# A change to a kernel

A Trainium2 kernel in raw Bass. Each change is traced through the code before it is run; then its result is given, and at the end why.

## The inputs

From the reference program:

~~~python
kernel_name = 'mk_adaln_d1_jaxref_r4_2e6611'
~~~

The reference program's inputs, by name, type and shape:

~~~text
L0_attn_x: float32 [16, 512, 256]
L0_attn_qkv_w: float32 [768, 256]
L0_attn_qkv_b: float32 [768]
L0_attn_proj_w: float32 [256, 256]
L0_attn_proj_b: float32 [256]
L0_ffn_gate_kernel: float32 [256, 16]
L0_ffn_gate_bias: float32 [16]
L0_ffn_w_gate: float32 [16, 256, 128]
L0_ffn_w_up: float32 [16, 256, 128]
L0_ffn_w_down: float32 [16, 128, 256]
L0_ffn_sw_gate: float32 [256, 256]
L0_ffn_sw_up: float32 [256, 256]
L0_ffn_sw_down: float32 [256, 256]
L0_c: float32 [16, 256]
L0_wmod: float32 [256, 1536]
~~~

## The kernel

This version passes the check below. Parts that the changes do not touch are left out, as marked.

~~~python
from contextlib import ExitStack
import numpy as np
import concourse.bass as bass
from concourse import mybir
F32 = mybir.dt.float32
F32R = mybir.dt.float32r
BF16 = mybir.dt.bfloat16
ALU = mybir.AluOpType
ACT = mybir.ActivationFunctionType
AX = mybir.AxisListType
P = 128
NB, N, C = 16, 512, 256
H, HD = 16, 16
HALF = HD // 2
E, M = 16, 128
SLOTS = E + 2
TT = N // P
CT = C // P
Q4 = H // 4
LN_EPS = 1e-5
TOPK_EPS = 1e-20
ROUTE_SCALE = 2.5
GATE_MIN = 0.25
SM_SCALE = float(HD) ** -0.5
CONST_DMAS = 11
SENTINEL = -3.0e38
Q_PART = (0, 0, 1, 1, 0, 2)
K_PART = (0, 1, 0, 1, 2, 0)
GROUPS = len(Q_PART)
ROWS = GROUPS * HD
SHIFT_ROWS = 2
SA, CA, GA, GPB, SB, CB, GB = range(0, 14, 2)
MODS = 14
PAIRS = H * TT // 2
RING = PAIRS + 2
TILES = H * TT
GRP = TILES // 4
LN_STEPS = 3 * TT + 1
ROPE_STEPS = 12
PART_STEPS = 8
NORM_STEPS = 4
RT_STEPS = 32
STACK_DMAS = 2 * 2 * GROUPS
SHARED = SLOTS - E
MAX_SLOTS = range(1, 8)
EXP_GROUPS = {8: 4, 9: 3, 10: 3, 11: 3, 12: 3}
FOLDED = 2
FOLD_SLOTS = MAX_SLOTS[:-1]
ROWS_SLOT = MAX_SLOTS[-1] + 1
FOLD_STEPS = 5
LOAD_X = 3
LN1_STATS, LN1_ROWS, LN1_TURN, LN1_SPLIT = 9, 10, 11, 12
TAIL = 13
VW = HD + 1
def build(nc, x, cT, wmod, wqkv, qkb, vb, pw, pb, gk, gb, wffn, cosT, sinT, ident_in, tri_in, out):
    ctx = ExitStack()
    with ctx:
        def sb(name, shape, dt=F32):
            return ctx.enter_context(nc.sbuf_tensor(name, shape, dt))
        def sem(name):
            return ctx.enter_context(nc.semaphore(name))
# ... lines 62 to 70 left out
        ident = sb("ident", [P, P])
# ... lines 72 to 91 left out
        hf = sb("hf", [P, CT, N])
# ... lines 93 to 106 left out
        cd = nc.dram_tensor("combine_rows", [E, N], F32, kind="Internal").ap()
        S4 = ctx.enter_context(nc.psum_tensor("S4", [P, 4, N], F32))
        S = [S4[:, i, :] for i in range(4)]
        G = ctx.enter_context(nc.psum_tensor("G", [P, N], F32))
        U = ctx.enter_context(nc.psum_tensor("U", [P, N], F32))
        Y = [ctx.enter_context(nc.psum_tensor(f"Y{i}", [P, N], F32)) for i in range(2)]
        O = S[3]
# ... lines 114 to 136 left out
        rs_ = cut(5, 4 * TT)
# ... lines 138 to 148 left out
        def upper(ap):
            return ap.bitcast(BF16)[:, 1::2]
# ... lines 151 to 162 left out
        s_ht1, s_ht2 = sem("s_ht1"), sem("s_ht2")
        s_he1, s_he2 = sem("s_he1"), sem("s_he2")
# ... lines 165 to 175 left out
        s_rd = sem("s_rd")
# ... lines 177 to 185 left out
        s_at = sem("s_at")
        s_rs = sem("s_rs")
        s_lg = sem("s_lg")
        s_la = sem("s_la")
        s_rt = sem("s_rt")
        s_ct = sem("s_ct")
        s_ce = sem("s_ce")
# ... lines 193 to 202 left out
        s_yt = sem("s_yt")
        s_ya = sem("s_ya")
        s_out = sem("s_out")
        s_x2 = sem("s_x2")
        def later(b):
            return not isinstance(b, int) or b > 0
# ... lines 209 to 231 left out
        ring_act, ring_dve = by_act.count(True), by_act.count(False)
        steps_of_folds = FOLD_STEPS * len(FOLD_SLOTS)
        def maxima_of(e):
            own = [item for item in ring_of[e] if item not in folded.get(e, [])]
            return own[0:2] + [("fold", e - 1)] * (e - 1 in folded) + own[2:]
# ... lines 237 to 251 left out
        def _(sp):
# ... lines 253 to 260 left out
            def shift_rows(b, half):
                sp.wait_ge(s_rd, ring_dve * b + nth[ring_at[("rows", half)]])
                for part in range(SHIFT_ROWS):
                    dst = qs[ROWS + part:ROWS + part + 1, half * 8:half * 8 + 8, :] \
                        .rearrange("o h n -> o (h n)").rearrange("o (r q) -> o r q", q=P)
                    sp.dma_start(dst, mT[:, half, part, :]).then_inc(s_mrow[half], 16)
# ... lines 267 to 289 left out
            def store(f):
                sp.wait_ge(s_ya, 2 * f + 4)
                sp.nop(nofuse=True)
                sp.dma_start(out_t[f], x2[:, :, :]).then_inc(s_out, 16)
# ... lines 294 to 313 left out
            def iteration(b, first=False, last=False):
                f = b - 1
                for e in range(0 if first else 1, SLOTS):
                    if e == rows_slot[0] + 1:
                        shift_rows(b, 0)
                    if e == rows_slot[1] + 1:
                        shift_rows(b, 1)
                    if first:
                        if e >= 2:
                            sp.wait_ge(s_wlo, 2 * (e - 1))
                        sp.dma_start(stage[e % 2][:, 0:768], wffn[e]).then_inc(s_stage[e % 2], 16)
                    elif 3 <= e + 1 < E:
                        load_cb(f, e + 1)
                    if e == LOAD_X and not last:
                        load_x_ln(b, first)
                    if e == LN1_TURN:
                        load_x_res(b, last)
                    if e == TAIL and not last:
                        stack(b + 1, 0)
                    if e == TAIL + 2 and not last:
                        stack(b + 1, 1)
                combine_rows(b)
                if not first:
                    store(f)
                keep_residual(b, first)
# ... lines 339 to 341 left out
            for dst, src in ((c_raw.rearrange("p (c b) -> p c b", c=CT), cT.rearrange("(c p) b -> p c b", p=P)),
# ... lines 343 to 347 left out
                             (qkb_s[:, :], qkb), (pb_s[:, :], pb), (pw_s[:, :, :], pw)):
                sp.dma_start(dst, src).then_inc(s_const, 16)
            stack(0, 0)
            stack(0, 1)
# ... lines 352 to 372 left out
            def in_low(f, e):
                pool.wait_ge(s_ih, SLOTS * f + e + 1)
                if e or later(f):
                    pool.wait_ge(s_dn, SLOTS * f + e)
                pool.tensor_tensor(in_lo[:, :], ff[:, e % 2, :], in_hi[:, :].bitcast(F32),
                                   ALU.subtract).then_inc(s_fp, 1)
            def remainders(n, t, which):
                for r in range(2):
                    k = PART_STEPS * n + 4 * t + 2 * which + r
                    pool.wait_ge(s_pa, k + 1)
                    dst = rope_a[r] if which == 0 else parts[t][:, 2, r, :]
                    pool.tensor_tensor(dst, rope_a[r], parts[t][:, which, r, :], ALU.subtract).then_inc(s_pp, 1)
            def rstd(n, s_ln, ve, r, s_r):
                pool.wait_ge(s_ln, LN_STEPS * n + 2 * TT + 1)
                pool.tensor_tensor(r[:, :], ve[:, :], mhalf[:, :], ALU.pow).then_inc(s_r, 1)
            def h_low(b):
                for c in range(CT):
                    pool.wait_ge(s_hh2, 2 * b + c + 1)
                    pool.tensor_tensor(h_lo[:, c, :], hf[:, c, :], h_hi[:, c, :].bitcast(F32),
                                       ALU.subtract).then_inc(s_hs2, 1)
# ... lines 393 to 401 left out
            def iteration(b, first=False, last=False):
                f = b - 1
                for e in range(0 if first else 1, SLOTS):
                    if first:
                        weights_lo(e)
                    if e == SLOTS - 1:
                        h_low(b)
                    if not first:
                        combine(f, e)
                    if not last:
                        if e == LN1_ROWS:
                            rstd(b + 1, s_ln1, ve1, rstd1, s_rstd1)
                        if e == TAIL:
                            remainders(b + 1, 0, 0)
                        if e == TAIL + 2:
                            remainders(b + 1, 1, 1)
                    if not first:
                        in_low(f, e)
                    if not last:
                        if e == TAIL:
                            remainders(b + 1, 0, 1)
                        if e == TAIL + 1:
                            remainders(b + 1, 1, 0)
                    if e == TAIL + 1:
                        rstd(b, s_ln2, ve2, rstd2, s_rstd2)
                combine(b, 0)
                in_low(b, 0)
# ... lines 429 to 441 left out
        def _(act):
            def mod(b, k):
                return modB[:, bass.ds(b * MODS + k, 1)]
            def gate_tanh(f, e):
                act.wait_ge(s_g, SLOTS * f + e + 1)
                if e >= 2 or later(f):
                    act.wait_ge(s_fp, 2 * SLOTS * f + 2 * e - 2)
                act.activation(ff[:, e % 2, :], G[:, :], ACT.Tanh, scale=0.5).then_inc(s_th, 1)
            def in_high(f, e):
                act.wait_ge(s_fd, 2 * SLOTS * f + 2 * e + 2)
                if e or later(f):
                    act.wait_ge(s_dn, SLOTS * f + e)
                act.activation(in_hi[:, :], ff[:, e % 2, :], ACT.Copy).then_inc(s_ih, 1)
            def copy_pair(b, e, j):
                slot = FOLD_SLOTS.index(e)
                i = ring_at[folded[e][j]]
                act.wait_ge(s_smx, RING * b + i + 1)
                if slot >= 2:
                    act.wait_ge(s_fo, steps_of_folds * b + FOLD_STEPS * (slot - 2) + 1)
                lo = 0 if i % 2 == 0 else 2
                act.activation(tiles_b[slot % 2][:, 2 * j:2 * j + 2, :], S4[:, lo:lo + 2, :],
                               ACT.Copy).then_inc(s_ra, 1)
            def exp_group(b, g):
                for j in range(4):
                    s = 4 * g + j
                    act.wait_ge(s_st, TILES * b + s + 1)
                    if j == 0 and g >= 2:
                        act.wait_ge(s_pv, GRP * b + g - 1)
                    act.activation(pt[:, g % 2, j, :], S[s % 3], ACT.Exp, scale=SM_SCALE).then_inc(s_ex, 1)
            def h_evac(n, banks, s_ht, s_he, scale, bias):
                for c in range(CT):
                    act.wait_ge(s_ht, 2 * n + 2)
                    act.activation(hf[:, c, :], banks[c], ACT.Identity, scale=mod(n, scale + c),
                                   bias=mod(n, bias + c)).then_inc(s_he, 1)
            def part_copies(n, t, which):
                for r in range(2):
                    if which == 0:
                        act.wait_ge(s_rope, ROPE_STEPS * n + 6 * t + 3 * (r + 1))
                    else:
                        act.wait_ge(s_pp, PART_STEPS * n + 4 * t + r + 1)
                    act.activation(parts[t][:, which, r, :], rope_a[r], ACT.Copy).then_inc(s_pa, 1)
            def proj_evac(b):
                for c in range(CT):
                    act.wait_ge(s_pj, 2 * b + c + 1)
                    act.activation(hf[:, c, :], S[2 + c], ACT.Identity, scale=mod(b, GA + c),
                                   bias=mod(b, GPB + c)).then_inc(s_ae, 1)
            def logits_copy(b):
                act.wait_ge(s_lg, 2 * b + 1)
                act.copy(nrm[0:E, :], S[2][0:E, :]).then_inc(s_la, 1)
            def router_tanh(b):
                act.wait_ge(s_lg, 2 * b + 2)
                if later(b):
                    act.wait_ge(s_rt, RT_STEPS * b)
                act.activation(rv[:, :, :].rearrange("p t e -> p (t e)"), S[3][:, 0:TT * E], ACT.Tanh,
                               scale=0.5).then_inc(s_la, 1)
            def combine_copy(f):
                act.wait_ge(s_ct, f + 1)
                act.copy(nrm[0:E, :], S[0][0:E, :]).then_inc(s_ce, 1)
            def y_evac(f):
                act.wait_ge(s_dn, SLOTS * (f + 1))
                for c in range(CT):
                    act.activation(hf[:, c, :], Y[c][:, :], ACT.Copy, scale=mod(f, GB + c)).then_inc(s_ye, 1)
            def h_high(b, first):
                act.wait_ge(s_he2, 2 * b + 2)
                if not first:
                    act.wait_ge(s_u, SLOTS * b)
                for c in range(CT):
                    act.activation(h_hi[:, c, :], hf[:, c, :], ACT.Copy).then_inc(s_hh2, 1)
            def weights_hi(e):
                act.wait_ge(s_stage[e % 2], 16 * (e // 2 + 1))
                st = stage[e % 2]
                act.activation(wgu_hi[:, e, :, :, :].rearrange("p a c m -> p (a c m)"), st[:, 0:512],
                               ACT.Copy).then_inc(s_whi, 1)
                act.activation(wd_hi[:, e, :], st[:, 512:768], ACT.Copy).then_inc(s_whi, 1)
            def iteration(b, first=False, last=False):
                f = b - 1
                for e in range(0 if first else 1, SLOTS):
                    if e == LN1_TURN and not last:
                        h_evac(b + 1, (G[:, :], U[:, :]), s_ht1, s_he1, CA, SA)
                    gs = groups_of.get(e, [])
                    if e == LN1_TURN:
                        for g in gs[0:1]:
                            exp_group(b, g)
                    if first:
                        weights_hi(e)
                    else:
                        gate_tanh(f, e)
                    for j in range(len(folded.get(e, []))):
                        copy_pair(b, e, j)
                    for g in gs[1:3] if e == LN1_TURN else gs[0:3]:
                        exp_group(b, g)
                    if e == TAIL and not last:
                        part_copies(b + 1, 0, 0)
                    if e == TAIL + 2 and not last:
                        part_copies(b + 1, 1, 1)
                    if e == TAIL + 3:
                        logits_copy(b)
                    if e == SLOTS - 1:
                        h_high(b, first)
                        combine_copy(b)
                        gate_tanh(b, 0)
                    if not first:
                        in_high(f, e)
                    for g in gs[3:]:
                        exp_group(b, g)
                    if e == TAIL:
                        if not last:
                            part_copies(b + 1, 0, 1)
                        proj_evac(b)
                    if e == TAIL + 1 and not last:
                        part_copies(b + 1, 1, 0)
                    if e == TAIL + 2:
                        h_evac(b, S[2:4], s_ht2, s_he2, CB, SB)
                    if e == TAIL + 3:
                        router_tanh(b)
                if not first:
                    y_evac(f)
                in_high(b, 0)
            act.wait_ge(s_const, 16 * CONST_DMAS)
            act.activation(c_tanh, c_raw, ACT.Tanh, scale=0.5).then_inc(s_cact, 1)
            act.wait_ge(s_pre, PRE_STEPS)
# ... lines 563 to 575 left out
        def _(pe):
            def split_mm(out_ap, w_hi, w_lo, x_hi, x_lo, first, last):
                pe.matmul(out_ap, w_hi, x_hi, start=first, stop=False)
                pe.matmul(out_ap, w_hi, x_lo, start=False, stop=False)
                return pe.matmul(out_ap, w_lo, upper(x_hi), start=False, stop=last)
            def gate(f, e, turned=False):
                if e == 0:
                    pe.wait_ge(s_hs2, 2 * f + 2)
                if e or later(f):
                    pe.wait_ge(s_fd, 2 * SLOTS * f + 2 * e - 1)
                if e == LN1_TURN and turned:
                    pe.wait_ge(s_he1, 2 * f + 6)
                for c in range(CT):
                    mm = split_mm(G[:, :], wgu_hi[:, e, 0, c, :], wgu_lo[:, e, 0, c, :],
                                  h_hi[:, c, :], h_lo[:, c, :], c == 0, c == CT - 1)
                mm.then_inc(s_g, 1)
            def up(f, e):
                if e or later(f):
                    pe.wait_ge(s_fd, 2 * SLOTS * f + 2 * e)
                for c in range(CT):
                    mm = split_mm(U[:, :], wgu_hi[:, e, 1, c, :], wgu_lo[:, e, 1, c, :],
                                  h_hi[:, c, :], h_lo[:, c, :], c == 0, c == CT - 1)
                mm.then_inc(s_u, 1)
            def down(f, e, halves=range(CT)):
                for c in halves:
                    if c == 0:
                        pe.wait_ge(s_ih, SLOTS * f + e + 1)
                        pe.wait_ge(s_fp, 2 * SLOTS * f + 2 * e + 2)
                    mm = split_mm(Y[c][:, :], wd_hi[:, e, c * P:(c + 1) * P], wd_lo[:, e, c * P:(c + 1) * P],
                                  in_hi[:, :], in_lo[:, :], e == 0, e == SLOTS - 1)
                    if c == CT - 1:
                        mm.then_inc(s_dn, 1)
            def max_item(b, item):
                kind, k = item
                i = ring_at[item]
                banks = (S[0], S[1]) if i % 2 == 0 else (S[2], S[3])
                if i >= 2:
                    if by_act[i - 2]:
                        pe.wait_ge(s_ra, ring_act * b + nth[i - 2])
                    else:
                        pe.wait_ge(s_rd, ring_dve * b + nth[i - 2])
                elif i == 0:
                    pe.wait_ge(s_stk, 16 * STACK_DMAS * (b + 1))
                    pe.wait_ge(s_vb, TT * (b + 1))
                    if later(b):
                        pe.wait_ge(s_ce, b)
                elif later(b):
                    pe.wait_ge(s_ya, 2 * b)
                if kind == "pair":
                    for j in range(2):
                        h, q = divmod(2 * k + j, TT)
                        mm = pe.matmul(banks[j], qs[0:ROWS, h, q * P:(q + 1) * P], ks[0:ROWS, h, :],
                                       start=True, stop=True)
                    mm.then_inc(s_smx, 1)
                else:
                    pe.wait_ge(s_mm, 4 * b + 2 * k + 2)
                    for part in range(2):
                        mm = pe.transpose(banks[1].bitcast(BF16)[0:32, part * P:(part + 1) * P],
                                          m12[:, k, part, :], ident_b[:, :])
                    mm.then_inc(s_smx, 1)
            def scores_times_v(b, g):
                quad, kt = divmod(g, TT)
                if g == 0:
                    pe.wait_ge(s_mrow[0], 32 * b + 32)
                    pe.wait_ge(s_rd, ring_dve * (b + 1) - 1)
                if quad == 2 and kt == 0:
                    pe.wait_ge(s_mrow[1], 32 * b + 32)
                for j in range(4):
                    s, h = 4 * g + j, 4 * quad + j
                    if s >= 3:
                        pe.wait_ge(s_ex, TILES * b + s - 2)
                    pe.matmul(S[s % 3], ks[0:ROWS + SHIFT_ROWS, h, kt * P:(kt + 1) * P],
                              qs[0:ROWS + SHIFT_ROWS, h, :], start=True, stop=True).then_inc(s_st, 1)
                    if g and j % 2:
                        times_v(b, g - 1, range(j - 1, j + 1))
            def times_v(b, g, heads=range(4)):
                quad, kt = divmod(g, TT)
                if g == 0 and 0 in heads:
                    pe.wait_ge(s_rd, ring_dve * (b + 1))
                if kt == 0 and quad and 0 in heads:
                    pe.wait_ge(s_nm, NORM_STEPS * Q4 * b + NORM_STEPS * (quad - 1) + 1)
# ... lines 657 to 661 left out
                if 3 in heads:
                    mm.then_inc(s_pv, 1)
            def h_transposes(src, banks, s_ht):
                for c in range(CT):
                    for t in range(TT):
                        mm = pe.transpose(banks[c][:, t * P:(t + 1) * P], src[:, t, c * P:(c + 1) * P], ident[:, :])
                    mm.then_inc(s_ht, 1)
            def qk(n, t):
                if t == 0:
                    pe.wait_ge(s_hs1, 4 * n + 4)
                else:
                    pe.wait_ge(s_rope, ROPE_STEPS * n + 6)
                for r in range(2):
                    col = (2 * t + r) * P
                    for c in range(CT):
                        mm = split_mm(S[r], wqkv_hi[:, c, col:col + P], wqkv_lo[:, c, col:col + P],
                                      h1_hi[:, c, :], h1_lo[:, c, :], c == 0, c == CT - 1)
                    mm.then_inc(s_qk, 1)
            def v_proj(n):
                pe.wait_ge(s_rope, ROPE_STEPS * n + 12)
                for t in range(TT):
                    o = S[t // 2][:, (t % 2) * C:(t % 2 + 1) * C]
                    tok = slice(t * P, (t + 1) * P)
                    for c in range(CT):
                        pe.matmul(o, h1_hi[:, c, tok], wqkv_hi[:, c, 2 * C:], start=(c == 0), stop=False)
                        pe.matmul(o, h1_lo[:, c, tok], wqkv_hi[:, c, 2 * C:], start=False, stop=False)
                        mm = pe.matmul(o, upper(h1_hi[:, c, tok]), wqkv_lo[:, c, 2 * C:],
                                       start=False, stop=(c == CT - 1))
                    if t % 2:
                        mm.then_inc(s_v, 1)
            def projection(b):
                pe.wait_ge(s_nm, NORM_STEPS * Q4 * (b + 1))
                for c in range(CT):
                    for quad in range(Q4):
                        mm = pe.matmul(S[2 + c], pw_s[:, quad, c * P:(c + 1) * P], on[:, quad, :],
                                       start=(quad == 0), stop=(quad == Q4 - 1))
                    mm.then_inc(s_pj, 1)
            def back_transposes(src, s_t):
                for t in range(TT):
                    for c in range(CT):
                        o = (t % 2) * C + c * P
                        mm = pe.transpose(S[2 + t // 2][:, o:o + P], src[:, c, t * P:(t + 1) * P], ident[:, :])
                    if t % 2:
                        mm.then_inc(s_t, 1)
            def logits(b):
                pe.wait_ge(s_he2, 2 * b + 2)
                for c in range(CT):
                    mm = pe.matmul(S[2][0:E, :], gk_s[:, c, :], hf[:, c, :], start=(c == 0), stop=(c == CT - 1))
                mm.then_inc(s_lg, 1)
            def logit_transposes(b):
                pe.wait_ge(s_la, 2 * b + 1)
                pe.nop(nofuse=True)
                for t in range(TT):
                    mm = pe.transpose(S[3][:, t * E:(t + 1) * E], nrm[0:E, t * P:(t + 1) * P], ident[0:E, 0:E])
                mm.then_inc(s_lg, 1)
            def combine_transposes(f):
                pe.wait_ge(s_rt, RT_STEPS * (f + 1))
                for t in range(TT):
                    mm = pe.transpose(S[0][0:E, t * P:(t + 1) * P], comb[:, t, :], ident[:, :])
                mm.then_inc(s_ct, 1)
            def iteration(b, first=False, last=False):
                f = b - 1
                for e in range(0 if first else 1, SLOTS):
# ... lines 725 to 743 left out
                            qk(b + 1, 0)
                    if e == TAIL + 1 and not last:
                        qk(b + 1, 1)
                    if e == TAIL + 2 and not last:
                        v_proj(b + 1)
                    if e == TAIL + 3:
                        logits(b)
                    if not first:
                        up(f, e)
                    if e == TAIL + 3:
                        logit_transposes(b)
                    for item in items[1:2]:
                        max_item(b, item)
                    for g in gs[1:2]:
                        scores_times_v(b, g)
                    if not first:
                        down(f, e - 1, range(CT)[0:1])
                    for item in items[2:3]:
                        max_item(b, item)
                    for g in gs[2:3]:
                        scores_times_v(b, g)
# ... lines 765 to 771 left out
                        projection(b)
                    if e == TAIL + 1:
                        pe.wait_ge(s_ae, 2 * b + 2)
                        back_transposes(hf, s_at)
                    if e == TAIL + 2:
                        pe.wait_ge(s_ln2, LN_STEPS * (b + 1))
                        h_transposes(hft, S[2:4], s_ht2)
                if not last:
                    pe.wait_ge(s_vb, TT * (b + 2))
                combine_transposes(b)
                gate(b, 0)
                up(b, 0)
                if not first:
                    down(f, SLOTS - 1)
                    y_back(f, 2 * b + 2)
            def y_back(f, router_reads):
                pe.wait_ge(s_la, router_reads)
                pe.wait_ge(s_ye, 2 * f + 2)
                back_transposes(hf, s_yt)
            pe.wait_ge(s_wmod, 16)
            pe.wait_ge(s_pre, SILU_STEPS)
            for k in range(6 * CT):
                for c in range(CT):
                    mm = pe.matmul(S[2][:, k * NB:(k + 1) * NB], wmod_v[:, c, k * P:(k + 1) * P],
                                   c_silu[:, c * NB:(c + 1) * NB], start=(c == 0), stop=(c == CT - 1))
            mm.then_inc(s_modp, 1)
            pe.wait_ge(s_ln1, LN_STEPS)
            h_transposes(xa, S[0:2], s_ht1)
# ... lines 800 to 810 left out
                up(f, e)
                down(f, e - 1)
            down(f, SLOTS - 1)
            y_back(f, 2 * NB)
        @block.vector
        def _(dve):
            def gated(f, e):
                dve.wait_ge(s_th, SLOTS * f + e + 1)
                dve.scalar_tensor_tensor(ff[:, e % 2, :], ff[:, e % 2, :], 1.0, G[:, :], ALU.add,
                                         ALU.mult).then_inc(s_fd, 1)
            def times_up(f, e):
                dve.wait_ge(s_u, SLOTS * f + e + 1)
                dve.wait_ge(s_fp, 2 * SLOTS * f + 2 * e + 1)
                dve.tensor_tensor(ff[:, e % 2, :], ff[:, e % 2, :], U[:, :], ALU.mult).then_inc(s_fd, 1)
            def max_item(b, item):
                kind, k = item
                if kind == "fold":
                    return fold(b, k)
                i = ring_at[item]
                lo = 0 if i % 2 == 0 else 2
                dve.wait_ge(s_smx, RING * b + i + 1)
                if kind == "rows":
                    src = S[lo + 1].bitcast(BF16)[0:32, 0:2 * P]
                    dve.tensor_copy(mT[:, k, :, :].rearrange("r a q -> r (a q)"), src).then_inc(s_rd, 1)
                    return
                dve.tensor_reduce(mx[:, 2 * k:2 * k + 2], S4[:, lo:lo + 2, :], AX.X, ALU.max,
                                  negate=True).then_inc(s_rd, 1)
                for half in range(2):
                    if half_done[half] == item:
                        dve.wait_ge(s_rd, ring_dve * b + nth[i])
                        split_maxima(b, half)
            def fold(b, e):
                slot = FOLD_SLOTS.index(e)
                k = steps_of_folds * b + FOLD_STEPS * slot
                src = tiles_b[slot % 2]
                dve.wait_ge(s_ra, ring_act * b + FOLDED * (slot + 1))
                for step, dst in enumerate(folds):
                    n = N >> step + 1
                    if step:
                        dve.wait_ge(s_fo, k + step)
                    dve.tensor_tensor(dst, src[:, :, 0:n], src[:, :, n:2 * n], ALU.max).then_inc(s_fo, 1)
                    src = dst
                dve.wait_ge(s_fo, k + len(folds))
                first = folded[e][0][1]
                dve.tensor_reduce(mx[:, 2 * first:2 * (first + FOLDED)], src, AX.X, ALU.max,
                                  negate=True).then_inc(s_fo, 1)
                for half in range(2):
                    if half_done[half] == ("fold", e):
                        dve.wait_ge(s_fo, k + FOLD_STEPS)
                        split_maxima(b, half)
            def split_maxima(b, half):
                m = mx[:, 32 * half:32 * half + 32]
                dve.tensor_copy(m12[:, half, 0, :], m).then_inc(s_mm, 1)
                dve.wait_ge(s_mm, 4 * b + 2 * half + 1)
                dve.tensor_tensor(m12[:, half, 1, :], m, m12[:, half, 0, :], ALU.subtract).then_inc(s_mm, 1)
# ... lines 866 to 883 left out
            def ln_stats(n, st, mv, ve, s_ln):
                for t in range(TT):
                    dve.bn_stats(st[:, t, :], xa[:, t, :]).then_inc(s_ln, 1)
                for t in range(TT):
                    dve.wait_ge(s_ln, LN_STEPS * n + TT)
                    dve.nop(nofuse=True)
                    dve.bn_aggr(mv[:, t, :], st[:, t, :]).then_inc(s_ln, 1)
                dve.wait_ge(s_ln, LN_STEPS * n + 2 * TT)
                dve.tensor_scalar(ve[:, :], mv[:, :, 1], LN_EPS, None, ALU.add).then_inc(s_ln, 1)
            def ln_rows(n, dst, mv, r, s_ln, s_r):
                dve.wait_ge(s_r, n + 1)
                for t in range(TT):
                    dve.tensor_scalar(dst[:, t, :], xa[:, t, :], mv[:, t, 0:1], r[:, t:t + 1],
                                      ALU.subtract, ALU.mult).then_inc(s_ln, 1)
            def split_h1(n):
                for c in range(CT):
                    dve.wait_ge(s_he1, 2 * n + c + 1)
                    dve.tensor_copy(h1_hi[:, c, :], hf[:, c, :]).then_inc(s_hs1, 1)
                for c in range(CT):
                    dve.wait_ge(s_hs1, 4 * n + c + 1)
                    dve.tensor_tensor(h1_lo[:, c, :], hf[:, c, :], h1_hi[:, c, :].bitcast(F32),
                                      ALU.subtract).then_inc(s_hs1, 1)
            def rope(n, t):
                b0, b1 = qkb_s[:, 2 * t:2 * t + 1], qkb_s[:, 2 * t + 1:2 * t + 2]
                k = 6 * t
                for r in range(2):
                    c0, c1, op = ((cos_s, sin_s, ALU.subtract), (sin_s, cos_s, ALU.add))[r]
                    dve.wait_ge(s_qk, 4 * n + 2 * t + 1)
                    if t:
                        dve.wait_ge(s_pp, PART_STEPS * n + 3 + r)
                    dve.scalar_tensor_tensor(rope_a[r], S[0], b0, c0[:, :], ALU.add,
                                             ALU.mult).then_inc(s_rope, 1)
                    dve.wait_ge(s_qk, 4 * n + 2 * t + 2)
                    if k:
                        dve.wait_ge(s_rope, ROPE_STEPS * n + k)
                    elif later(n):
                        dve.wait_ge(s_nm, NORM_STEPS * Q4 * n)
                    dve.scalar_tensor_tensor(rope_b, S[1], b1, c1[:, :], ALU.add,
                                             ALU.mult).then_inc(s_rope, 1)
                    dve.wait_ge(s_rope, ROPE_STEPS * n + k + 2)
                    dve.tensor_tensor(rope_a[r], rope_a[r], rope_b, op).then_inc(s_rope, 1)
                    k += 3
            def v_bias(n):
                for t in range(TT):
                    dve.wait_ge(s_v, 2 * n + t // 2 + 1)
                    dve.tensor_tensor(v_heads[t][:, :, 0:HD],
                                      S[t // 2][:, (t % 2) * C:(t % 2 + 1) * C].rearrange("p (h d) -> p h d", h=H),
                                      vb_s[:, :].rearrange("p (h d) -> p h d", h=H), ALU.add).then_inc(s_vb, 1)
            def add_y(f):
                x2f = x2[:, :, :].rearrange("p t c -> p (t c)")
                dve.wait_ge(s_x2, 16 * f + 16)
                for i in range(2):
                    dve.wait_ge(s_yt, 2 * f + i + 1)
                    dve.tensor_tensor(x2f[:, i * N:(i + 1) * N], S[2 + i], x2f[:, i * N:(i + 1) * N],
                                      ALU.add).then_inc(s_ya, 1)
            def residual(b):
                xaf = xa[:, :, :].rearrange("p t c -> p (t c)")
                dve.wait_ge(s_xres, 16 * b + 16)
                for i in range(2):
                    dve.wait_ge(s_at, 2 * b + i + 1)
                    dve.tensor_tensor(xaf[:, i * N:(i + 1) * N], S[2 + i], xaf[:, i * N:(i + 1) * N],
                                      ALU.add).then_inc(s_rs, 1)
            def router(b):
                done = 0
                def count(ins):
                    nonlocal done
                    ins.then_inc(s_rt, 1)
                    done += 1
                def step(ins):
                    count(ins)
                    dve.wait_ge(s_rt, RT_STEPS * b + done)
                count(dve.memset(rw[:, :, E:E + 4], SENTINEL))
                dve.wait_ge(s_la, 2 * b + 2)
                step(dve.tensor_scalar(rv[:, :, :], rv[:, :, :], 0.5, 0.5, ALU.mult, ALU.add))
                step(dve.tensor_tensor(rv[:, :, :], rv[:, :, :],
                                       gb_s[:, :].unsqueeze(1).broadcast_to([P, TT, E]), ALU.add))
                v4 = rv[:, :, :].rearrange("p t (g k) -> p (t g) k", k=4)
                p2, q2 = rp, rq
                count(dve.tensor_tensor(p2, v4[:, :, 0:2], v4[:, :, 2:4], ALU.max))
                step(dve.tensor_tensor(q2, v4[:, :, 0:2], v4[:, :, 2:4], ALU.min))
                top, mid, low, gs, rank = (rs_[:, i, :] for i in range(5))
                count(dve.tensor_tensor(top, p2[:, :, 0], p2[:, :, 1], ALU.max))
                count(dve.tensor_tensor(mid, p2[:, :, 0], p2[:, :, 1], ALU.min))
                step(dve.tensor_tensor(low, q2[:, :, 0], q2[:, :, 1], ALU.max))
                step(dve.tensor_tensor(mid, mid, low, ALU.max))
                step(dve.tensor_tensor(gs, top, mid, ALU.add))
                gs3 = gs.rearrange("p (t g) -> p t g", g=4)
                other = gs3.unsqueeze(2).broadcast_to([P, TT, 4, 4])
                own = gs3.unsqueeze(3).broadcast_to([P, TT, 4, 4])
                gt = rk[:, 0, :].rearrange("p (t a b) -> p t a b", a=4, b=4)
                eq = rk[:, 1, :].rearrange("p (t a b) -> p t a b", a=4, b=4)
                count(dve.tensor_tensor(gt, other, own, ALU.is_gt))
                step(dve.tensor_tensor(eq, other, own, ALU.is_equal))
                eq2 = rk[:, 1, :].rearrange("p (t a) -> p t a", t=TT)
                step(dve.tensor_tensor(eq2, eq2, tri[:, :].unsqueeze(1).broadcast_to([P, TT, 16]), ALU.mult))
                step(dve.tensor_tensor(rk[:, 0, :], rk[:, 0, :], rk[:, 1, :], ALU.add))
                step(dve.tensor_reduce(rank, rk[:, 0, :].rearrange("p (a b) -> p a b", b=4), AX.X, ALU.add))
                step(dve.tensor_scalar(rank, rank, 1.5, None, ALU.is_lt))
                step(dve.tensor_tensor(rw[:, :, 0:E].rearrange("p t (g k) -> p t g k", k=4),
                                       rv[:, :, :].rearrange("p t (g k) -> p t g k", k=4),
                                       rank.rearrange("p (t g) -> p t g", g=4).unsqueeze(3)
                                       .broadcast_to([P, TT, 4, 4]), ALU.mult))
                dve.nop(nofuse=True)
                for t in range(TT):
                    count(dve.max(r8[:, t, :], rw[:, t, 0:E]))
                dve.wait_ge(s_rt, RT_STEPS * b + done)
                step(dve.memset(r8[:, :, 4:8], SENTINEL))
                dve.nop(nofuse=True)
                for t in range(TT):
                    count(dve.match_replace(rr[:, t, :], r8[:, t, :], rw[:, t, :], -SENTINEL))
                dve.wait_ge(s_rt, RT_STEPS * b + done)
                step(dve.tensor_tensor(rsel[:, :, :], rr[:, :, 0:E], rw[:, :, 0:E], ALU.not_equal))
                step(dve.tensor_tensor(rsel[:, :, :], rsel[:, :, :], rw[:, :, 0:E], ALU.mult))
                step(dve.tensor_reduce(rsum[:, 0, :], rsel[:, :, :], AX.X, ALU.add))
                step(dve.tensor_scalar(rsum[:, 1, :], rsum[:, 0, :], TOPK_EPS, None, ALU.add))
                step(dve.reciprocal(rsum[:, 2, :], rsum[:, 1, :]))
                step(dve.scalar_tensor_tensor(comb[:, :, :], rsel[:, :, :], 0.5 * ROUTE_SCALE,
                                              rsum[:, 2, :].unsqueeze(2).broadcast_to([P, TT, E]),
                                              ALU.mult, ALU.mult))
                assert done == RT_STEPS, done
            def iteration(b, first=False, last=False):
                f = b - 1
                for e in range(0 if first else 1, SLOTS):
                    items = ring_of.get(e, [])
                    gs = groups_of.get(e, [])
                    early = [g // 4 - 1 for g in gs[0:1] if g and g % 4 == 0]
                    late = [g // 4 - 1 for g in gs[1:] if g % 4 == 0]
                    if not first:
                        gated(f, e)
                    work = maxima_of(e) if e in ring_of else []
                    for item in work[0:1]:
                        max_item(b, item)
                    if e == LN1_SPLIT and not last:
                        split_h1(b + 1)
                    for quad in early:
                        norm(b, quad)
                    if e == TAIL:
                        norm(b, Q4 - 1)
                        if not last:
                            rope(b + 1, 0)
                    if e == TAIL + 2:
                        ln_rows(b, hft, mv2, rstd2, s_ln2, s_rstd2)
                        if not last:
                            v_bias(b + 1)
                    if not first:
                        times_up(f, e)
                    for item in work[1:]:
                        max_item(b, item)
                    for quad in late:
                        norm(b, quad)
                    if not last:
                        if e == LN1_STATS:
                            dve.wait_ge(s_xln, 16 * b + 32)
                            ln_stats(b + 1, st1, mv1, ve1, s_ln1)
                        if e == LN1_ROWS:
                            ln_rows(b + 1, xa, mv1, rstd1, s_ln1, s_rstd1)
                    if e == TAIL + 1:
                        if not last:
                            rope(b + 1, 1)
                        residual(b)
                        dve.wait_ge(s_rs, 2 * b + 2)
                        ln_stats(b, st2, mv2, ve2, s_ln2)
                    if e == TAIL + 3:
                        router(b)
                gated(b, 0)
                times_up(b, 0)
                if first:
                    dve.nop(nofuse=True).then_inc(s_ya, 2)
                else:
                    add_y(f)
            pre = [0]
            def step(ins):
                ins.then_inc(s_pre, 1)
                pre[0] += 1
                dve.wait_ge(s_pre, pre[0])
# ... lines 1059 to 1103 left out
SILU_STEPS = 7
PRE_STEPS = SILU_STEPS + 2 + 6 + 10 + 1
# ... lines 1106 to 1113 left out
    def cols(w):
        return w.reshape(C, 2, M).transpose(1, 0, 2)
    gate = np.concatenate([cols(a["L0_ffn_sw_gate"]), a["L0_ffn_w_gate"]])
    up = np.concatenate([cols(a["L0_ffn_sw_up"]), a["L0_ffn_w_up"]])
    gu = np.stack([gate, up], 1).reshape(SLOTS, 2, CT, P, M).transpose(0, 3, 1, 2, 4).reshape(SLOTS, P, 4 * M)
    down = np.concatenate([a["L0_ffn_sw_down"].reshape(2, M, C), a["L0_ffn_w_down"]])
# ... lines 1120 to 1129 left out
def kernel(**inputs):
# ... lines 1131 to 1134 left out
    args = {k: nc.dram_tensor(k, v.shape, F32, kind="ExternalInput").ap() for k, v in arrays.items()}
    out = nc.dram_tensor("out", (NB, N, C), F32, kind="ExternalOutput").ap()
# ... lines 1137 to 1140 left out
~~~

## The check

Each version is built for the chip and then run in the instruction-level simulator with its race detector on. The run must end, and the outputs must be finite and agree with the reference within bounds. A version can fail by a data race, a semaphore race, a deadlock, NaN or inf, wrong values, a read of memory that it has not written, or a refusal by the build. The simulator fills memory that was never written with NaN and refuses most reads of bytes that still belong to an earlier tile.

## Change 1, to the kernel above

~~~diff
--- before.py
+++ after.py
@@ -458,7 +458,7 @@
                 act.wait_ge(s_smx, RING * b + i + 1)
                 if slot >= 2:
                     act.wait_ge(s_fo, steps_of_folds * b + FOLD_STEPS * (slot - 2) + 1)
-                lo = 0 if i % 2 == 0 else 2
+                lo = 2 if i % 2 == 0 else 0
                 act.activation(tiles_b[slot % 2][:, 2 * j:2 * j + 2, :], S4[:, lo:lo + 2, :],
                                ACT.Copy).then_inc(s_ra, 1)
             def exp_group(b, g):
@@ -534,14 +534,14 @@
                         part_copies(b + 1, 0, 0)
                     if e == TAIL + 2 and not last:
                         part_copies(b + 1, 1, 1)
+                    if e == TAIL + 2:
+                        h_evac(b, S[2:4], s_ht2, s_he2, CB, SB)
+                    if e == SLOTS - 1:
+                        h_high(b, first)
+                    if not first:
+                        in_high(f, e)
                     if e == TAIL + 3:
                         logits_copy(b)
-                    if e == SLOTS - 1:
-                        h_high(b, first)
-                        combine_copy(b)
-                        gate_tanh(b, 0)
-                    if not first:
-                        in_high(f, e)
                     for g in gs[3:]:
                         exp_group(b, g)
                     if e == TAIL:
@@ -550,12 +550,12 @@
                         proj_evac(b)
                     if e == TAIL + 1 and not last:
                         part_copies(b + 1, 1, 0)
-                    if e == TAIL + 2:
-                        h_evac(b, S[2:4], s_ht2, s_he2, CB, SB)
                     if e == TAIL + 3:
                         router_tanh(b)
                 if not first:
                     y_evac(f)
+                gate_tanh(b, 0)
+                combine_copy(b)
                 in_high(b, 0)
             act.wait_ge(s_const, 16 * CONST_DMAS)
             act.activation(c_tanh, c_raw, ACT.Tanh, scale=0.5).then_inc(s_cact, 1)
@@ -608,7 +608,7 @@
             def max_item(b, item):
                 kind, k = item
                 i = ring_at[item]
-                banks = (S[0], S[1]) if i % 2 == 0 else (S[2], S[3])
+                banks = (S[2], S[3]) if i % 2 == 0 else (S[0], S[1])
                 if i >= 2:
                     if by_act[i - 2]:
                         pe.wait_ge(s_ra, ring_act * b + nth[i - 2])
@@ -616,11 +616,10 @@
                         pe.wait_ge(s_rd, ring_dve * b + nth[i - 2])
                 elif i == 0:
                     pe.wait_ge(s_stk, 16 * STACK_DMAS * (b + 1))
+                else:
                     pe.wait_ge(s_vb, TT * (b + 1))
                     if later(b):
-                        pe.wait_ge(s_ce, b)
-                elif later(b):
-                    pe.wait_ge(s_ya, 2 * b)
+                        pe.wait_ge(s_ya, 2 * b)
                 if kind == "pair":
                     for j in range(2):
                         h, q = divmod(2 * k + j, TT)
@@ -630,20 +629,22 @@
                 else:
                     pe.wait_ge(s_mm, 4 * b + 2 * k + 2)
                     for part in range(2):
-                        mm = pe.transpose(banks[1].bitcast(BF16)[0:32, part * P:(part + 1) * P],
+                        mm = pe.transpose(S[3].bitcast(BF16)[0:32, part * P:(part + 1) * P],
                                           m12[:, k, part, :], ident_b[:, :])
                     mm.then_inc(s_smx, 1)
             def scores_times_v(b, g):
                 quad, kt = divmod(g, TT)
                 if g == 0:
                     pe.wait_ge(s_mrow[0], 32 * b + 32)
-                    pe.wait_ge(s_rd, ring_dve * (b + 1) - 1)
+                    pe.wait_ge(s_rd, ring_dve * (b + 1) - 2)
                 if quad == 2 and kt == 0:
                     pe.wait_ge(s_mrow[1], 32 * b + 32)
                 for j in range(4):
                     s, h = 4 * g + j, 4 * quad + j
                     if s >= 3:
                         pe.wait_ge(s_ex, TILES * b + s - 2)
+                    elif s == 2:
+                        pe.wait_ge(s_rd, ring_dve * (b + 1) - 1)
                     pe.matmul(S[s % 3], ks[0:ROWS + SHIFT_ROWS, h, kt * P:(kt + 1) * P],
                               qs[0:ROWS + SHIFT_ROWS, h, :], start=True, stop=True).then_inc(s_st, 1)
                     if g and j % 2:
@@ -696,11 +697,11 @@
                         mm = pe.matmul(S[2 + c], pw_s[:, quad, c * P:(c + 1) * P], on[:, quad, :],
                                        start=(quad == 0), stop=(quad == Q4 - 1))
                     mm.then_inc(s_pj, 1)
-            def back_transposes(src, s_t):
+            def back_transposes(src, banks, s_t):
                 for t in range(TT):
                     for c in range(CT):
                         o = (t % 2) * C + c * P
-                        mm = pe.transpose(S[2 + t // 2][:, o:o + P], src[:, c, t * P:(t + 1) * P], ident[:, :])
+                        mm = pe.transpose(banks[t // 2][:, o:o + P], src[:, c, t * P:(t + 1) * P], ident[:, :])
                     if t % 2:
                         mm.then_inc(s_t, 1)
             def logits(b):
@@ -744,20 +745,18 @@
                             qk(b + 1, 0)
                     if e == TAIL + 1 and not last:
                         qk(b + 1, 1)
+                    if not first:
+                        up(f, e)
                     if e == TAIL + 2 and not last:
                         v_proj(b + 1)
-                    if e == TAIL + 3:
-                        logits(b)
-                    if not first:
-                        up(f, e)
-                    if e == TAIL + 3:
-                        logit_transposes(b)
                     for item in items[1:2]:
                         max_item(b, item)
                     for g in gs[1:2]:
                         scores_times_v(b, g)
                     if not first:
                         down(f, e - 1, range(CT)[0:1])
+                    if e == TAIL + 3:
+                        logits(b)
                     for item in items[2:3]:
                         max_item(b, item)
                     for g in gs[2:3]:
@@ -772,22 +771,25 @@
                         projection(b)
                     if e == TAIL + 1:
                         pe.wait_ge(s_ae, 2 * b + 2)
-                        back_transposes(hf, s_at)
+                        back_transposes(hf, S[2:4], s_at)
                     if e == TAIL + 2:
                         pe.wait_ge(s_ln2, LN_STEPS * (b + 1))
                         h_transposes(hft, S[2:4], s_ht2)
+                    if e == TAIL + 3:
+                        logit_transposes(b)
+                if not first:
+                    down(f, SLOTS - 1)
+                gate(b, 0)
                 if not last:
                     pe.wait_ge(s_vb, TT * (b + 2))
                 combine_transposes(b)
-                gate(b, 0)
                 up(b, 0)
                 if not first:
-                    down(f, SLOTS - 1)
-                    y_back(f, 2 * b + 2)
-            def y_back(f, router_reads):
-                pe.wait_ge(s_la, router_reads)
+                    y_back(f, b + 1)
+            def y_back(f, combines):
+                pe.wait_ge(s_ce, combines)
                 pe.wait_ge(s_ye, 2 * f + 2)
-                back_transposes(hf, s_yt)
+                back_transposes(hf, S[0:2], s_yt)
             pe.wait_ge(s_wmod, 16)
             pe.wait_ge(s_pre, SILU_STEPS)
             for k in range(6 * CT):
@@ -811,7 +813,7 @@
                 up(f, e)
                 down(f, e - 1)
             down(f, SLOTS - 1)
-            y_back(f, 2 * NB)
+            y_back(f, NB)
         @block.vector
         def _(dve):
             def gated(f, e):
@@ -827,10 +829,10 @@
                 if kind == "fold":
                     return fold(b, k)
                 i = ring_at[item]
-                lo = 0 if i % 2 == 0 else 2
+                lo = 2 if i % 2 == 0 else 0
                 dve.wait_ge(s_smx, RING * b + i + 1)
                 if kind == "rows":
-                    src = S[lo + 1].bitcast(BF16)[0:32, 0:2 * P]
+                    src = S[3].bitcast(BF16)[0:32, 0:2 * P]
                     dve.tensor_copy(mT[:, k, :, :].rearrange("r a q -> r (a q)"), src).then_inc(s_rd, 1)
                     return
                 dve.tensor_reduce(mx[:, 2 * k:2 * k + 2], S4[:, lo:lo + 2, :], AX.X, ALU.max,
@@ -934,7 +936,7 @@
                 dve.wait_ge(s_x2, 16 * f + 16)
                 for i in range(2):
                     dve.wait_ge(s_yt, 2 * f + i + 1)
-                    dve.tensor_tensor(x2f[:, i * N:(i + 1) * N], S[2 + i], x2f[:, i * N:(i + 1) * N],
+                    dve.tensor_tensor(x2f[:, i * N:(i + 1) * N], S[i], x2f[:, i * N:(i + 1) * N],
                                       ALU.add).then_inc(s_ya, 1)
             def residual(b):
                 xaf = xa[:, :, :].rearrange("p t c -> p (t c)")
@@ -943,15 +945,18 @@
                     dve.wait_ge(s_at, 2 * b + i + 1)
                     dve.tensor_tensor(xaf[:, i * N:(i + 1) * N], S[2 + i], xaf[:, i * N:(i + 1) * N],
                                       ALU.add).then_inc(s_rs, 1)
-            def router(b):
-                done = 0
-                def count(ins):
-                    nonlocal done
-                    ins.then_inc(s_rt, 1)
-                    done += 1
+            top, mid, low, gs, rank = (rs_[:, i, :] for i in range(5))
+            done = [0]
+            def count(ins):
+                ins.then_inc(s_rt, 1)
+                done[0] += 1
+            def router_step(b, ins):
+                count(ins)
+                dve.wait_ge(s_rt, RT_STEPS * b + done[0])
+            def group_scores(b):
+                done[0] = 0
                 def step(ins):
-                    count(ins)
-                    dve.wait_ge(s_rt, RT_STEPS * b + done)
+                    router_step(b, ins)
                 count(dve.memset(rw[:, :, E:E + 4], SENTINEL))
                 dve.wait_ge(s_la, 2 * b + 2)
                 step(dve.tensor_scalar(rv[:, :, :], rv[:, :, :], 0.5, 0.5, ALU.mult, ALU.add))
@@ -961,12 +966,15 @@
                 p2, q2 = rp, rq
                 count(dve.tensor_tensor(p2, v4[:, :, 0:2], v4[:, :, 2:4], ALU.max))
                 step(dve.tensor_tensor(q2, v4[:, :, 0:2], v4[:, :, 2:4], ALU.min))
-                top, mid, low, gs, rank = (rs_[:, i, :] for i in range(5))
                 count(dve.tensor_tensor(top, p2[:, :, 0], p2[:, :, 1], ALU.max))
                 count(dve.tensor_tensor(mid, p2[:, :, 0], p2[:, :, 1], ALU.min))
                 step(dve.tensor_tensor(low, q2[:, :, 0], q2[:, :, 1], ALU.max))
                 step(dve.tensor_tensor(mid, mid, low, ALU.max))
                 step(dve.tensor_tensor(gs, top, mid, ALU.add))
+            def group_ranks(b):
+                def step(ins):
+                    router_step(b, ins)
+                dve.wait_ge(s_rt, RT_STEPS * b + done[0])
                 gs3 = gs.rearrange("p (t g) -> p t g", g=4)
                 other = gs3.unsqueeze(2).broadcast_to([P, TT, 4, 4])
                 own = gs3.unsqueeze(3).broadcast_to([P, TT, 4, 4])
@@ -983,15 +991,19 @@
                                        rv[:, :, :].rearrange("p t (g k) -> p t g k", k=4),
                                        rank.rearrange("p (t g) -> p t g", g=4).unsqueeze(3)
                                        .broadcast_to([P, TT, 4, 4]), ALU.mult))
+            def pick_experts(b):
+                def step(ins):
+                    router_step(b, ins)
+                dve.wait_ge(s_rt, RT_STEPS * b + done[0])
                 dve.nop(nofuse=True)
                 for t in range(TT):
                     count(dve.max(r8[:, t, :], rw[:, t, 0:E]))
-                dve.wait_ge(s_rt, RT_STEPS * b + done)
+                dve.wait_ge(s_rt, RT_STEPS * b + done[0])
                 step(dve.memset(r8[:, :, 4:8], SENTINEL))
                 dve.nop(nofuse=True)
                 for t in range(TT):
                     count(dve.match_replace(rr[:, t, :], r8[:, t, :], rw[:, t, :], -SENTINEL))
-                dve.wait_ge(s_rt, RT_STEPS * b + done)
+                dve.wait_ge(s_rt, RT_STEPS * b + done[0])
                 step(dve.tensor_tensor(rsel[:, :, :], rr[:, :, 0:E], rw[:, :, 0:E], ALU.not_equal))
                 step(dve.tensor_tensor(rsel[:, :, :], rsel[:, :, :], rw[:, :, 0:E], ALU.mult))
                 step(dve.tensor_reduce(rsum[:, 0, :], rsel[:, :, :], AX.X, ALU.add))
@@ -1000,7 +1012,7 @@
                 step(dve.scalar_tensor_tensor(comb[:, :, :], rsel[:, :, :], 0.5 * ROUTE_SCALE,
                                               rsum[:, 2, :].unsqueeze(2).broadcast_to([P, TT, E]),
                                               ALU.mult, ALU.mult))
-                assert done == RT_STEPS, done
+                assert done[0] == RT_STEPS, done
             def iteration(b, first=False, last=False):
                 f = b - 1
                 for e in range(0 if first else 1, SLOTS):
@@ -1023,10 +1035,12 @@
                             rope(b + 1, 0)
                     if e == TAIL + 2:
                         ln_rows(b, hft, mv2, rstd2, s_ln2, s_rstd2)
-                        if not last:
-                            v_bias(b + 1)
+                    if e == SLOTS - 1:
+                        group_ranks(b)
                     if not first:
                         times_up(f, e)
+                    if e == TAIL + 2 and not last:
+                        v_bias(b + 1)
                     for item in work[1:]:
                         max_item(b, item)
                     for quad in late:
@@ -1044,7 +1058,8 @@
                         dve.wait_ge(s_rs, 2 * b + 2)
                         ln_stats(b, st2, mv2, ve2, s_ln2)
                     if e == TAIL + 3:
-                        router(b)
+                        group_scores(b)
+                pick_experts(b)
                 gated(b, 0)
                 times_up(b, 0)
                 if first:
~~~

### Trace

1. Hunks in order.
 - ACT `copy_pair`: `lo` flips; even ring items read S2/S3, odd ones S0/S1.
 - ACT `iteration`: `h_evac(b)` (s_ht2, s_he2), `h_high` and `in_high` move ahead of `logits_copy`. `gate_tanh(b, 0)` and `combine_copy(b)` move after `y_evac`, with the tanh first.
 - PE `max_item`: banks flip; item 0 waits only s_stk; item 1 waits s_vb and s_ya; the s_ce wait goes; rows transposes always use S[3].
 - PE `scores_times_v`: s_rd threshold -2, then -1 at s == 2.
 - PE `back_transposes`: takes banks; `y_back` uses S0/S1.
 - PE `iteration`: `up`, `v_proj`, `logits`, `logit_transposes`, the last `down` and `gate(b, 0)` are reordered. `y_back` waits s_ce.
 - DVE: `lo` flips, rows read S[3], `add_y` reads S[i], the router is cut in three, and `v_bias` follows `times_up`.

2. Bank map of the ring. Item 0 is written by PE to S2/S3; DVE or ACT reads `lo = 2`. Item 1 is S0/S1 on both sides. Item 2 waits the release of item 0, the same banks. A pair's producer and consumer agree at every parity.

3. Rows item. RING = 34, indices 0..33. Does S[3] suit the second rows item? The old code waited all but the last s_rd before S0..S2, which fits rows 1 at i = 33. New: item 31 in S0/S1, 32 in S2/S3, 33 in S[3]. Item 33 waits `s_mm, 4 * b + 2 * k + 2`, which `split_maxima` gives after the last pair of its half has been reduced. If that pair is 32, S[3] is free. The order of the ring is in left-out lines, so the index of rows 0 cannot be checked; at an even index it would have the ordinary two-bank protection.

4. Score banks. With that order, s_rd = total - 2 means item 31 is read, so tiles 0 and 1 may write S0/S1. Total - 1 covers item 32 before s = 2 writes S2. `times_v` waits the full total before O = S[3]. The thresholds agree with the new banks.

5. Item 0 in S2/S3 without s_vb. The last users in iteration b-1 are `logits_copy` (S2) and `router_tanh` (S3). `logit_transposes` waits s_la for the first. `combine_transposes` waits `s_rt, RT_STEPS * (f + 1)`, and the router began after `s_la, 2 * b + 2`, which covers the second. `add_y` no longer touches S2/S3. Item 0 is ordered.

6. Item 1 in S0/S1, b >= 2. Earlier users: `v_bias` reads (s_vb, TT*(b+1), waited), `combine_copy(b-1)` reads S[0], and `add_y(b-2)` reads S0/S1 (s_ya 2b, waited). For `combine_copy(b-1)`, iteration b-1 was not first, so its `y_back(f, b + 1)` executed `pe.wait_ge(s_ce, combines)` with the value b. Covered.

7. Item 1, b = 1. Iteration 0 skips `y_back`, since `if not first` guards it. Waits before item 1: s_vb >= 8 and s_ya >= 2. The latter comes from `dve.nop(nofuse=True).then_inc(s_ya, 2)` after `times_up(0, 0)`. Does that imply `combine_copy(0)` is complete? `times_up(0,0)` waits s_u >= 1 and s_fp >= 1; `gated(0,0)` waits s_th >= 1. ACT now issues `gate_tanh(b, 0)` and then `combine_copy(b)`, so s_th = 1 fires before the copy completes. Before the change the copy came first, and the ring also had `pe.wait_ge(s_ce, b)` at item 0. Both orderings are gone.

8. Could another edge supply it? In iteration 1 at e = 1, `gate(0,1)` waits s_fd >= 1 and `up(0,1)` s_fd >= 2, both from DVE work on (0,0). `items[1:2]` follows at once. FOLDED = 2 ring items are folded in slot 1, so that slice is non-empty and is item 1 in ring order. `down(f, e - 1, range(CT)[0:1])` waits `s_ih` >= 1, and `in_high(0,0)` follows the copy on ACT, but the printed `down` stands after item 1. s_stk is from stacks issued by SP at TAIL and TAIL + 2, before `combine_rows(0)`. s_vb is from `v_bias(1)` at e = 15. The s_fp of `combine(0, 0)` comes from a left-out body; SLOTS = E + 2 with the shared weights stacked first makes e = 0 a shared expert, whose combine need not take a routed row. No printed edge carries s_ce = 1 to PE here.

9. The conflict: ACT `act.copy(nrm[0:E, :], S[0][0:E, :])` reads S0, quadrant 0, waiting only s_ct >= 1. PE item 1 writes `banks[0]` = S[0], all 128 partitions, with start=True. The Trainium skill (PSUM) says that two engines on one bank and quadrant at once raise a collision, and that PSUM is to be guarded with semaphores by bank and quadrant. PE's own order `combine_transposes(0)` then item 1 does not order the ACT read.

10. Remaining S0/S1 use. `y_back` writes S0/S1 after s_ce; S1's `v_bias` read is covered by `s_vb, TT * (b + 2)`, or on the last iteration by the score reads finished before projection. `add_y` waits s_yt per bank: half 0 after t = 1, half 1 after t = 3. Those match S[0] and S[1].

11. Deadlock search at e = 16, 17 and the tail. ACT `h_evac` at 15 waits s_ht2; PE gets there after `down(f, 14)`, which needs only in_high 14, already issued. ACT `h_high` at 17 waits s_u >= 18b; `up(f, 17)` waits s_fd for (f,16), available. `y_evac(f)` waits s_dn 18(f+1); PE now runs `down(f, SLOTS - 1)` before `gate(b, 0)`, and its s_ih and s_fp come from in_high and in_low of e = 17, earlier on their queues. Then gate, tanh, `combine_transposes` after `pick_experts`, copy and `y_back` advance without a cycle.

12. hf reuse: `y_evac` overwrites hf while Pool `h_low(b)` may read it? Pool issues `h_low(b)` ahead of `in_low(f, 17)`, but issue alone is not completion across Q7 cores. Each core takes its own partitions in order, and an instruction completes when all cores are done, so s_fp for in_low(f,17), waited by the last `down`, covers it. PE `logits` reads hf earlier, covered by s_lg through s_la.

13. Router split: `done[0]` resets in `group_scores` only; the later parts wait the running count before reading rs_, rv, rw. A total of 32 is asserted, the instruction list is unchanged, and `pick_experts` runs before `gated(b, 0)`.

14. Weighing: values, counts and liveness close. The one open access is ACT's read of S[0] in `combine_copy(0)` against item 1 of iteration 1, whose s_ce wait was dropped just where `y_back` does not replace it. An unseen wait in `combine` could still order it, and rows 0 rests on an unseen index. The forecast is a data race on PSUM bank S[0].

Verdict before the run: it fails with a data race (chance of passing: 27 in 100).

### Result

The version failed with a data race.

~~~text
PsumBankConflict: PSUM bank conflict (core 0): PE WRITE(S4) and the earlier Activation READ(S4) both use PSUM bank 0, partitions 0-31, and nothing orders them: the earlier instruction is Activation instruction #143 and engine PE is only synchronized with Activation instructions through #142.
Prior Instruction I-1360 : ACT TensorCopy wait:S[s_ct]>=1 out=[dt.float32@nrm_set:[[512, 16], [1, 512]]] in=[dt.float32@S4_set:[[2048, 16], [1, 512]]]  update:S[s_ce]++1
Current Instruction I-3118 :  PE Matmult wait:S[s_ya]>=R[PE_tmp_3115] out=[dt.float32@S4_set:[[2048, 128], [1, 512]]] in=[dt.bfloat16@ks_set+512:[[8192, 96], [1, 512]], dt.bfloat16@qs_set+768:[[8192, 96], [1, 128]]] start_tensor_calc=True stop_tensor_calc=True tile_size=(128, 128) tile_position=(0, 0) 
~~~

## Trying a fix

Steps 7 and 9 found this: Activation #143 is `combine_copy(0)` reading bank 0 under s_ct >= 1, PE I-3118 is item 1 of iteration 1, held only by s_ya. PE's knowledge stops at #142, likely `gate_tanh(0, 0)`. Item 1 must again wait s_ce for b, which its new bank requires.

~~~diff
--- before.py
+++ after.py
@@ -620,4 +620,5 @@
                     pe.wait_ge(s_vb, TT * (b + 1))
                     if later(b):
+                        pe.wait_ge(s_ce, b)
                         pe.wait_ge(s_ya, 2 * b)
                 if kind == "pair":
~~~

`combine_copy` adds one to s_ce per iteration, so a wait for b covers the copy of iteration b-1 before S[0] is overwritten. That copy depends only on PE work issued earlier, and the next increment needs a later `combine_transposes`, so neither a deadlock nor an unordered increment follows. The remaining risk is a second race, in the cut router or the left-out ring order, that the stop at this message hid. Chance of passing: 84 in 100.

The patched version passed the check.

The run confirms the order in the check's model; the patched version was not run on a chip. The patch cures the fault and gives up only item 1's overlap with the copy. Issuing `combine_copy(b)` before `gate_tanh(b, 0)` should order it too, since `gated(0, 0)` waits `s_th`; that was not run. "held only by s_ya" is false: item 1 also waits `s_vb`. "depends only on PE work" is false: `combine_transposes` waits DVE's `s_rt`, and `gate_tanh` in later iterations waits Pool's `s_fp`.

## Why change 1 failed

Two engines on one PSUM bank and quadrant must be ordered, as the message and the Trainium skill's PSUM page state. The original had `pe.wait_ge(s_ce, b)` at item 0 and issued the copy before the tanh. On a chip an overlap raises `PSUM_COLLISION` and mostly returns wrong data to the reader. Whether the two overlap on a chip was not tried, and no wait rules it out.

The trace in hindsight. The forecast was right, by the reported cause. Steps 7 to 9 decided it, and they hold. One detail elsewhere is false and one is loose. Step 11 says that `down(f, 14)` needs only `in_high` 14, while its code also waits `s_fp` for `in_low` 14 on Pool. Step 12 is right that `s_lg` covers the `logits` read of `hf`, but `s_la` is not needed for it: ACT's own wait on `s_lg` in `logits_copy`, ahead of `y_evac`, is enough.

Step 8 rested partly on the left-out body of `combine` and on a guess that its e = 0 takes no routed row. The result settles that no hidden edge orders the copy. Step 3's unseen index of rows 0 is settled for the simulator by the pass of the patched version, which keeps those lines. The trace named no second fault, and the run of the patched version showed none.

To carry over. When PSUM banks are swapped and a wait is moved to another consumer, check every iteration in which that consumer is skipped. Then follow the remaining waits back through the other engines, and check whether they reach the accessing engine before or after its access.
